# Second half of the first gate network: PSUM bank, its place in the first attention trip, and the ordering around bank 6

A Trainium2 kernel in raw Bass, reviewed for correctness before it was run.

## The reference

~~~python
import numpy as np
import jax
import jax.numpy as jnp
def _softmax(x, axis=-1):
    return jax.nn.softmax(x, axis=axis)
def _gelu(x):
    return jax.nn.gelu(x, approximate=True)
def _silu(x):
    return jax.nn.silu(x)
def _sigmoid(x):
    return jax.nn.sigmoid(x)
def _layernorm(x, axis=-1, eps=1e-05):
    m = jnp.mean(x, axis=axis, keepdims=True)
    v = jnp.var(x, axis=axis, keepdims=True)
    return (x - m) / jnp.sqrt(v + eps)
def _scatter_add(tgt, idx, src, axis=0):
    return tgt.at[idx].add(src)
def _segment_sum(src, seg, n):
    return jax.ops.segment_sum(src, seg, n)
kernel_name = 'mk_adaln_attn_ffn_d1_seqx_r4_7b1700'
def setup_inputs(seed: int=0):
    np.random.seed(seed)
    _w = jnp.asarray
    def _rec_inputs():
        import jax
        import jax.numpy as jnp
        _rk = jax.random.key(seed)
        x = -0.0003929 + 0.9999 * jax.random.normal(jax.random.fold_in(_rk, 1), (64, 64, 256), jnp.float32)
        _lenS = 64 - jax.random.randint(jax.random.fold_in(_rk, 7), (64,), 0, max(1, 64 // 4) + 1, jnp.int32)
        _lenS2 = 64 - jax.random.randint(jax.random.fold_in(_rk, 8), (64,), 0, max(1, 64 // 4) + 1, jnp.int32)
        itok_B_0_2 = jax.random.randint(jax.random.fold_in(_rk, 11), (64,), 0, 3, jnp.int32)
        return (x, itok_B_0_2)
    x, itok_B_0_2 = _rec_inputs()
    def _L0_cond_setup():
        import jax, jax.numpy as jnp
        import numpy as np
        D_MODEL = 256
        D_FF = 1024
        N_EXPERTS = 5
        BATCH = 8
        SEQ = 512
        def _gated_ffn(x, wi0, wi1, wo):
            g = jax.nn.gelu(x @ wi0, approximate=True)
            l = x @ wi1
            return g * l @ wo
        key = jax.random.key(seed)
        ks = jax.random.split(key, 12)
        s = 0.02
        inp = {'hidden_states': jax.random.normal(ks[0], (BATCH, SEQ, D_MODEL), jnp.float32), 'type_label': jax.random.randint(ks[1], (BATCH,), 0, N_EXPERTS, jnp.int32), 'Wi0': jax.random.normal(ks[2], (N_EXPERTS, D_MODEL, D_FF), jnp.float32) * s, 'Wi1': jax.random.normal(ks[3], (N_EXPERTS, D_MODEL, D_FF), jnp.float32) * s, 'Wo': jax.random.normal(ks[4], (N_EXPERTS, D_FF, D_MODEL), jnp.float32) * s, 'sWi0': jax.random.normal(ks[5], (D_MODEL, D_FF), jnp.float32) * s, 'sWi1': jax.random.normal(ks[6], (D_MODEL, D_FF), jnp.float32) * s, 'sWo': jax.random.normal(ks[7], (D_FF, D_MODEL), jnp.float32) * s, 'g0': jax.random.normal(ks[8], (2 * D_MODEL, D_MODEL), jnp.float32) * s, 'g1': jax.random.normal(ks[9], (D_MODEL, 2), jnp.float32) * s}
        return inp
    _L0_cond_all = _L0_cond_setup()
    _L0_cond_in = {k: v for k, v in _L0_cond_all.items() if k in ('Wi0', 'Wi1', 'Wo', 'sWi0', 'sWi1', 'sWo', 'g0', 'g1')}
    del _L0_cond_all
    def _L0_attn_setup():
        import jax, jax.numpy as jnp
        import numpy as np
        import math
        HIDDEN = 256
        HEADS = 16
        HEAD_DIM = HIDDEN // HEADS
        B, S = (2, 512)
        def _xavier(key, shape):
            fan_in, fan_out = (shape[1], shape[0])
            limit = math.sqrt(6.0 / (fan_in + fan_out))
            return jax.random.uniform(key, shape, jnp.float32, -limit, limit)
        key = jax.random.key(seed)
        ks = jax.random.split(key, 5)
        x = jax.random.normal(ks[0], (B, S, HIDDEN), jnp.float32)
        Wq = _xavier(ks[1], (HIDDEN, HIDDEN))
        Wk = _xavier(ks[2], (HIDDEN, HIDDEN))
        Wv = _xavier(ks[3], (HIDDEN, HIDDEN))
        Wo = _xavier(ks[4], (HIDDEN, HIDDEN))
        bq = jnp.zeros((HIDDEN,), jnp.float32)
        bk = jnp.zeros((HIDDEN,), jnp.float32)
        bv = jnp.zeros((HIDDEN,), jnp.float32)
        bo = jnp.zeros((HIDDEN,), jnp.float32)
        return {'x': x, 'Wq': Wq, 'bq': bq, 'Wk': Wk, 'bk': bk, 'Wv': Wv, 'bv': bv, 'Wo': Wo, 'bo': bo}
    _L0_attn_all = _L0_attn_setup()
    _L0_attn_in = {k: v for k, v in _L0_attn_all.items() if k in ('Wq', 'bq', 'Wk', 'bk', 'Wv', 'bv', 'Wo', 'bo')}
    del _L0_attn_all
    def _L0_cond2_setup():
        import jax, jax.numpy as jnp
        import numpy as np
        B, S, D, F, E = (8, 256, 256, 1024, 4)
        def _dense(x, wi, wo):
            return jax.nn.relu(x @ wi) @ wo
        key = jax.random.key(seed)
        ks = jax.random.split(key, 10)
        scale = 0.02
        return {'hidden_states': jax.random.normal(ks[0], (B, S, D), jnp.float32), 'type_idx': jax.random.randint(ks[1], (B,), 0, 3, jnp.int32), 'expert_wi': jax.random.normal(ks[2], (E, D, F), jnp.float32) * scale, 'expert_wo': jax.random.normal(ks[3], (E, F, D), jnp.float32) * scale, 'share_wi': jax.random.normal(ks[4], (3, D, F), jnp.float32) * scale, 'share_wo': jax.random.normal(ks[5], (3, F, D), jnp.float32) * scale, 'gate_vecs': jnp.array([[0.22, 0.22, 0.2, 0.2], [0.2, 0.22, 0.22, 0.2], [0.2, 0.2, 0.22, 0.22]], jnp.float32), 'gate_w1': jax.random.normal(ks[6], (4 * D, D), jnp.float32) * scale, 'gate_w2': jax.random.normal(ks[7], (D, 4), jnp.float32) * scale}
    _L0_cond2_all = _L0_cond2_setup()
    _L0_cond2_in = {k: v for k, v in _L0_cond2_all.items() if k in ('expert_wi', 'expert_wo', 'share_wi', 'share_wo', 'gate_vecs', 'gate_w1', 'gate_w2')}
    del _L0_cond2_all
    def _L0_ffn_setup():
        import jax, jax.numpy as jnp
        import numpy as np
        N_EMBD = 256
        N_EXPERTS = 8
        TOP_K = 2
        CAPACITY_FACTOR = 1.25
        key = jax.random.key(seed)
        ks = jax.random.split(key, 8)
        B, T, C, E, H = (8, 512, N_EMBD, N_EXPERTS, 4 * N_EMBD)
        w = lambda k, shape: jax.random.normal(k, shape, jnp.float32) * 0.02
        return {'x': jax.random.normal(ks[0], (B, T, C), jnp.float32), 'rW1': w(ks[1], (C, H)), 'rb1': jnp.zeros((H,), jnp.float32), 'rW2': w(ks[2], (H, H)), 'rb2': jnp.zeros((H,), jnp.float32), 'rW3': w(ks[3], (H, E)), 'rb3': jnp.zeros((E,), jnp.float32), 'eW1': w(ks[4], (E, C, H)), 'eb1': jnp.zeros((E, H), jnp.float32), 'eW2': w(ks[5], (E, H, C)), 'eb2': jnp.zeros((E, C), jnp.float32)}
    _L0_ffn_all = _L0_ffn_setup()
    _L0_ffn_in = {k: v for k, v in _L0_ffn_all.items() if k in ('rW1', 'rb1', 'rW2', 'rb2', 'rW3', 'rb3', 'eW1', 'eb1', 'eW2', 'eb2')}
    del _L0_ffn_all
    return {'x': x, 'itok_B_0_2': itok_B_0_2, 'L0_cond_Wi0': _L0_cond_in['Wi0'], 'L0_cond_Wi1': _L0_cond_in['Wi1'], 'L0_cond_Wo': _L0_cond_in['Wo'], 'L0_cond_sWi0': _L0_cond_in['sWi0'], 'L0_cond_sWi1': _L0_cond_in['sWi1'], 'L0_cond_sWo': _L0_cond_in['sWo'], 'L0_cond_g0': _L0_cond_in['g0'], 'L0_cond_g1': _L0_cond_in['g1'], 'L0_attn_Wq': _L0_attn_in['Wq'], 'L0_attn_bq': _L0_attn_in['bq'], 'L0_attn_Wk': _L0_attn_in['Wk'], 'L0_attn_bk': _L0_attn_in['bk'], 'L0_attn_Wv': _L0_attn_in['Wv'], 'L0_attn_bv': _L0_attn_in['bv'], 'L0_attn_Wo': _L0_attn_in['Wo'], 'L0_attn_bo': _L0_attn_in['bo'], 'L0_cond2_expert_wi': _L0_cond2_in['expert_wi'], 'L0_cond2_expert_wo': _L0_cond2_in['expert_wo'], 'L0_cond2_share_wi': _L0_cond2_in['share_wi'], 'L0_cond2_share_wo': _L0_cond2_in['share_wo'], 'L0_cond2_gate_vecs': _L0_cond2_in['gate_vecs'], 'L0_cond2_gate_w1': _L0_cond2_in['gate_w1'], 'L0_cond2_gate_w2': _L0_cond2_in['gate_w2'], 'L0_ffn_rW1': _L0_ffn_in['rW1'], 'L0_ffn_rb1': _L0_ffn_in['rb1'], 'L0_ffn_rW2': _L0_ffn_in['rW2'], 'L0_ffn_rb2': _L0_ffn_in['rb2'], 'L0_ffn_rW3': _L0_ffn_in['rW3'], 'L0_ffn_rb3': _L0_ffn_in['rb3'], 'L0_ffn_eW1': _L0_ffn_in['eW1'], 'L0_ffn_eb1': _L0_ffn_in['eb1'], 'L0_ffn_eW2': _L0_ffn_in['eW2'], 'L0_ffn_eb2': _L0_ffn_in['eb2']}
def reference(x, itok_B_0_2, L0_cond_Wi0, L0_cond_Wi1, L0_cond_Wo, L0_cond_sWi0, L0_cond_sWi1, L0_cond_sWo, L0_cond_g0, L0_cond_g1, L0_attn_Wq, L0_attn_bq, L0_attn_Wk, L0_attn_bk, L0_attn_Wv, L0_attn_bv, L0_attn_Wo, L0_attn_bo, L0_cond2_expert_wi, L0_cond2_expert_wo, L0_cond2_share_wi, L0_cond2_share_wo, L0_cond2_gate_vecs, L0_cond2_gate_w1, L0_cond2_gate_w2, L0_ffn_rW1, L0_ffn_rb1, L0_ffn_rW2, L0_ffn_rb2, L0_ffn_rW3, L0_ffn_rb3, L0_ffn_eW1, L0_ffn_eb1, L0_ffn_eW2, L0_ffn_eb2):
    import jax
    import jax.numpy as jnp
    def _L0_cond_ref(hidden_states, type_label, Wi0, Wi1, Wo, sWi0, sWi1, sWo, g0, g1):
        import jax, jax.numpy as jnp
        import numpy as np
        D_MODEL = 256
        D_FF = 1024
        N_EXPERTS = 5
        BATCH = 8
        SEQ = 512
        def _gated_ffn(x, wi0, wi1, wo):
            g = jax.nn.gelu(x @ wi0, approximate=True)
            l = x @ wi1
            return g * l @ wo
        share_out = _gated_ffn(hidden_states, sWi0, sWi1, sWo)
        wi0 = Wi0[type_label]
        wi1 = Wi1[type_label]
        wo = Wo[type_label]
        hg = jax.nn.gelu(jnp.einsum('bsd,bdf->bsf', hidden_states, wi0), approximate=True)
        hl = jnp.einsum('bsd,bdf->bsf', hidden_states, wi1)
        expert_out = jnp.einsum('bsf,bfd->bsd', hg * hl, wo)
        gate_in = jnp.concatenate([expert_out[:, 0], share_out[:, 0]], axis=-1)
        weights = jax.nn.softmax(jax.nn.relu(gate_in @ g0) @ g1, axis=-1)
        w0 = weights[:, 0][:, None, None]
        w1 = weights[:, 1][:, None, None]
        return expert_out * w0 + share_out * w1
    def _L0_attn_ref(x, Wq, bq, Wk, bk, Wv, bv, Wo, bo):
        import jax, jax.numpy as jnp
        import numpy as np
        import math
        HIDDEN = 256
        HEADS = 16
        HEAD_DIM = HIDDEN // HEADS
        B, S = (2, 512)
        def _xavier(key, shape):
            fan_in, fan_out = (shape[1], shape[0])
            limit = math.sqrt(6.0 / (fan_in + fan_out))
            return jax.random.uniform(key, shape, jnp.float32, -limit, limit)
        b, s, d = x.shape
        h, hd = (HEADS, HEAD_DIM)
        q = (x @ Wq.T + bq).reshape(b, s, h, hd).transpose(0, 2, 1, 3)
        k = (x @ Wk.T + bk).reshape(b, s, h, hd).transpose(0, 2, 1, 3)
        v = (x @ Wv.T + bv).reshape(b, s, h, hd).transpose(0, 2, 1, 3)
        scores = jnp.einsum('bhqd,bhkd->bhqk', q, k) / math.sqrt(hd)
        causal = jnp.tril(jnp.ones((s, s), bool))
        scores = jnp.where(causal, scores, -jnp.inf)
        attn = jax.nn.softmax(scores, axis=-1)
        out = jnp.einsum('bhqk,bhkd->bhqd', attn, v)
        out = out.transpose(0, 2, 1, 3).reshape(b, s, d)
        return out @ Wo.T + bo
    def _L0_cond2_ref(hidden_states, type_idx, expert_wi, expert_wo, share_wi, share_wo, gate_vecs, gate_w1, gate_w2):
        import jax, jax.numpy as jnp
        import numpy as np
        B, S, D, F, E = (8, 256, 256, 1024, 4)
        def _dense(x, wi, wo):
            return jax.nn.relu(x @ wi) @ wo
        s0 = _dense(hidden_states, share_wi[0], share_wo[0])
        s1 = _dense(hidden_states, share_wi[1], share_wo[1])
        s2 = _dense(hidden_states, share_wi[2], share_wo[2])
        idx_a = type_idx
        idx_b = type_idx + 1
        out_a = jnp.einsum('bsf,bfd->bsd', jax.nn.relu(jnp.einsum('bsd,bdf->bsf', hidden_states, expert_wi[idx_a])), expert_wo[idx_a])
        out_b = jnp.einsum('bsf,bfd->bsd', jax.nn.relu(jnp.einsum('bsd,bdf->bsf', hidden_states, expert_wi[idx_b])), expert_wo[idx_b])
        p = jax.nn.softmax(gate_vecs / 0.1, axis=-1)
        wa = p[type_idx, idx_a][:, None, None]
        wb = p[type_idx, idx_b][:, None, None]
        expert_out = out_a * wa + out_b * wb
        gi = jnp.concatenate([expert_out[:, 0], s0[:, 0], s1[:, 0], s2[:, 0]], axis=-1)
        g = jax.nn.softmax(jax.nn.relu(gi @ gate_w1) @ gate_w2, axis=-1)
        out = expert_out * g[:, 0, None, None] + s0 * g[:, 1, None, None] + s1 * g[:, 2, None, None] + s2 * g[:, 3, None, None]
        return out
    def _L0_ffn_ref(x, rW1, rb1, rW2, rb2, rW3, rb3, eW1, eb1, eW2, eb2):
        import jax, jax.numpy as jnp
        import numpy as np
        N_EMBD = 256
        N_EXPERTS = 8
        TOP_K = 2
        CAPACITY_FACTOR = 1.25
        B, T, C = x.shape
        E = rb3.shape[0]
        k = TOP_K
        capacity = int(T / E * CAPACITY_FACTOR)
        h = jax.nn.relu(x @ rW1 + rb1)
        h = jax.nn.relu(h @ rW2 + rb2)
        scales = jax.nn.softmax(h @ rW3 + rb3, axis=-1)
        topk_scales, topk_experts = jax.lax.top_k(scales, k)
        e_flat = topk_experts.reshape(B, T * k)
        onehot = jax.nn.one_hot(e_flat, E, dtype=jnp.int32)
        pos_excl = jnp.cumsum(onehot, axis=1) - onehot
        pos = jnp.take_along_axis(pos_excl, e_flat[..., None], axis=-1)[..., 0]
        keep = pos < capacity
        pos_c = jnp.where(keep, pos, capacity)
        b_idx = jnp.broadcast_to(jnp.arange(B)[:, None], (B, T * k))
        x_rep = jnp.repeat(x, k, axis=1)
        dispatched = jnp.zeros((E, B, capacity, C), x.dtype)
        dispatched = dispatched.at[e_flat, b_idx, pos_c].set(jnp.where(keep[..., None], x_rep, 0.0), mode='drop')
        hh = jax.nn.relu(jnp.einsum('ebnc,ech->ebnh', dispatched, eW1) + eb1[:, None, None, :])
        eout = jnp.einsum('ebnh,ehc->ebnc', hh, eW2) + eb2[:, None, None, :]
        gathered = eout[e_flat, b_idx, pos_c]
        gathered = jnp.where(keep[..., None], gathered, 0.0).reshape(B, T, k, C)
        out = jnp.sum(topk_scales[..., None] * gathered, axis=2)
        return out
    x = x + _L0_attn_ref(_L0_cond_ref(x, itok_B_0_2, L0_cond_Wi0, L0_cond_Wi1, L0_cond_Wo, L0_cond_sWi0, L0_cond_sWi1, L0_cond_sWo, L0_cond_g0, L0_cond_g1), L0_attn_Wq, L0_attn_bq, L0_attn_Wk, L0_attn_bk, L0_attn_Wv, L0_attn_bv, L0_attn_Wo, L0_attn_bo)
    x = x + _L0_ffn_ref(_L0_cond2_ref(x, itok_B_0_2, L0_cond2_expert_wi, L0_cond2_expert_wo, L0_cond2_share_wi, L0_cond2_share_wo, L0_cond2_gate_vecs, L0_cond2_gate_w1, L0_cond2_gate_w2), L0_ffn_rW1, L0_ffn_rb1, L0_ffn_rW2, L0_ffn_rb2, L0_ffn_rW3, L0_ffn_rb3, L0_ffn_eW1, L0_ffn_eb1, L0_ffn_eW2, L0_ffn_eb2)
    return x
_drawn_inputs = setup_inputs
def setup_inputs(seed=0):
    import zlib
    import numpy as np
    out = dict(_drawn_inputs(seed))
    spreads = {'L0_attn_bq': (0.0, 0.1),
     'L0_attn_bk': (0.0, 0.1),
     'L0_attn_bv': (0.0, 0.1),
     'L0_attn_bo': (0.0, 0.1),
     'L0_ffn_rb1': (0.0, 0.1),
     'L0_ffn_rb2': (0.0, 0.1),
     'L0_ffn_rb3': (0.0, 0.1),
     'L0_ffn_eb1': (0.0, 0.1),
     'L0_ffn_eb2': (0.0, 0.1)}
    factors = {}
    for name, (base, spread) in spreads.items():
        noise = np.random.default_rng([zlib.crc32(name.encode()), seed]).standard_normal(out[name].shape)
        drawn = base * np.exp(spread * noise) if base else spread * noise
        out[name] = jnp.asarray(drawn.astype(out[name].dtype))
    for name, factor in factors.items():
        out[name] = (out[name] * factor).astype(out[name].dtype)
    return out
~~~

## The kernel before

This version failed with a data race:

~~~text
PsumBankConflict: PSUM bank conflict (core 0): DVE READ(ps) and the earlier PE WRITE(ps) both use PSUM bank 7, partitions 0-31, and nothing orders them: the earlier instruction is PE instruction #3853 and engine DVE is only synchronized with PE instructions through #3840. Two engines may not access one 2048-byte PSUM bank within the same 32-partition quadrant at the same time, reads included and whether or not their bytes overlap (here partitions 0-63 on PE and 0-31 on DVE): the bank is one single-ported RAM per partition and the hardware does not arbitrate. On trn2 the NEFF runs to completion and NRT reports TRAINIUM_NC_ERROR_TYPE_PSUM_COLLISION (NRT_EXEC_COMPLETED_WITH_ERR, code 1004), a colliding read can return corrupted data and a colliding Activation or DVE write is mostly dropped; measured for every pairing of a PE write, an Activation read or write and a DVE read or write in one block, clean across quadrants and across banks. Order the two with a semaphore wait, or put them on different banks. (neuron-cc's scheduler fences such pairs, in a pass concourse does not run; Tile serializes the accesses to each PSUM bank.)
Prior Instruction I-10013 :  PE Matmult wait:S[mx]>=4 out=[dt.float32@ps_set+3584:[[4096, 64], [1, 128]]] in=[dt.bfloat16@identb_set:[[128, 128], [1, 128]], dt.bfloat16@small_set+64:[[464, 128], [1, 64]]] start_tensor_calc=True stop_tensor_calc=True tile_size=(128, 64) tile_position=(0, 0)  update:S[turn_mm]++1
[cut]
~~~

Parts that the change does not touch are left out, as marked.

~~~python
import numpy as np
import concourse.bass as bass
from concourse import mybir
from contextlib import ExitStack
F32, F16, BF16, I32, U32, U8 = (mybir.dt.float32, mybir.dt.float16, mybir.dt.bfloat16,
                                mybir.dt.int32, mybir.dt.uint32, mybir.dt.uint8)
ALU = mybir.AluOpType
ACT = mybir.ActivationFunctionType
AX = mybir.AxisListType
ds = bass.ds
B, S, D, F = 64, 64, 256, 1024
NT = B * S
KC, FC = D // 128, F // 128
H, HD = 16, 16
TYPES, E2 = 3, 4
NE, CAP = 8, int(S / 8 * 1.25)
GB = 4
CH = GB * S
NFULL = B // GB
CP = CH // 2
NTP = NT + CH
MAT = 2048
SLOT = 2 * MAT
NSLOT = 15
SLOTS = NE * CAP
NA = B // GB
NP = B // 2
FIRST_MOE = 29
TILES = ((0, 1, 2), (3, 4))
PER_E = B * CAP
SX, SW = 4.0, 64.0
SH = SX * SW
SO = SH * SW
SY, SA = 16.0, 16.0
SQ = SY * SA
SZ = 8.0
SR = SZ * SW
SEO, SCW = 64.0, 16.0
MASKED = -1e30
C_SHARE = (0, 1, 2)
C_EXP = 5
E_SHARE = ((3, 4), (1, 2), (13, 14))
E_EXP = 5
ATTN_W = 0
R_W1, R_W2 = 0, (3, 4, 1, 2)
MOE_W = ((13, 14), (10, 0))
ATTN_WORK = 5
FIRST_SLOTS = (3, 4, 13)
HID_SLOT = 14
SHIFT_SLOT = 14
H1_SLOT, H2_SLOT, ZSRC_SLOT = 5, 7, 13
GATE_AT = 12
GATE1_AT = 5
HB = B // 2
XE_SLOT, CT_SLOT = 5, 11
UNITS = 8 * KC * 2
EBF_SLOT = 1
def build(nc, a):
    ctx = ExitStack()
    with ctx:
        def sb(name, shape, dt):
            return ctx.enter_context(nc.sbuf_tensor(name, shape, dt))
        def sem(name):
            return ctx.enter_context(nc.semaphore(name))
        def scratch(name, shape, dt):
            return nc.dram_tensor(name, shape, dt, kind="Internal").ap()
# ... lines 67 to 86 left out
        gate_in = sb("gate_in", [128, 4, KC, B + GB], F32)
        gates = sb("gates", [128, B, 4], F32)
        bias = sb("bias", [128, 8 + 16 + 64], F32)
        outb = misc[:, 0:1024].rearrange("p (m n) -> p m n", m=2)
# ... lines 91 to 93 left out
        ps = ctx.enter_context(nc.psum_tensor("ps", [128, 8, 512], F32))
# ... lines 95 to 131 left out
        prob = misc[:, 2560:4608].rearrange("p (r n) -> p r n", r=2)
        selt = region(SHIFT_SLOT, 4096, BF16).rearrange("p (r j e k) -> p r j e k", r=2, j=8, e=2)
        def vp(j):
            return ps[j * 64:(j + 1) * 64, 6, :].rearrange("p (g d) -> p g d", d=HD)
# ... lines 136 to 143 left out
        bv2 = small[:, 123:125].bitcast(F16).rearrange("p (k h) -> p k h", k=KC)
        bv_sum = small[:, 125:127]
        sel_row = small[0:64, 128:160]
        h1 = region(H1_SLOT, 16384, F16).rearrange("p (f h n) -> p f h n", f=FC, h=2)
# ... lines 148 to 177 left out
        egt = misc[:, 1280:1280 + 2 * 384].rearrange("p (u n) -> p u n", u=2)
        ab = bias[:, 0:8].rearrange("p (w k) -> p w k", w=4)
        rb1, rb2 = bias[:, 8:16], bias[:, 16:24]
        eb1 = bias[:, 24:88]
# ... lines 182 to 186 left out
        starts, nchunks = small[:, 216:219], small[:, 220:223]
        gsum, tmp3 = small[:, 224:227], small[:, 228:231]
        scr = misc[:, 256:512]
        ones = misc[:, 0:128]
        batch_oh = misc[0:B, 128:192]
        gate_w1 = misc[:, 4608:6656].rearrange("p (k n) -> p k n", k=4 * KC)
        gate_w2 = misc[:, 2488:2496].rearrange("p (k j) -> p k j", k=2)
        gate_w2c = misc[:, 2440:2444].rearrange("p (k j) -> p k j", k=2)
        gate_hid = misc[0:64, 2048:2304]
        gate_hid_t = misc[:, 2304:2432].rearrange("p (k n) -> p k n", k=2)
        gate_soft, gate_mx, gate_diag = misc[0:64, 2432:2436], misc[0:64, 2436:2437], misc[0:64, 2048:2304]
        T_START, T_OFFC, T_OFFE, T_POS, T_PERM = 0, 20, 40, 64, 84
        cshare_d = scratch("cshare_d", [128, KC, NTP], F32)
        cexp_d = scratch("cexp_d", [128, KC, NTP], F32)
        parts_d = scratch("parts_d", [2 * NE, 128, 2, MAT], F16)
        x1_d = scratch("x1_d", [128, B, KC, S], F32)
        src_d = [scratch(f"src{j}_d", [128, KC, NTP], F32) for j in range(4)]
        s = {n: sem(n) for n in (
            "iotas", "dve", "small_in", "bias_in", "order_oh", "order_mm", "soft_sub", "soft_exp",
            "perm", "consts",
            "w_first_in0", "w_first_in1", "w_first_in2", "w_first_hi", "w_first_lo", "w_in0", "w_in1", "w_hi", "w_ready", "x_half", "x_in0", "x_in1", "x_hi", "x_lo",
            "gw_in", "gate_mm", "gate_rdy", "gates", "qbd_zero", "vbd_zero", "bv_mm", "norm_bias", "selt",
            "exsh_in0", "exsh_in1", "y_make", "y_hi", "y_lo", "qk_mm", "qk_hi", "qk_lo", "kpar", "qbd_in", "sa_mm",
            "mx", "turn_mm", "shift", "st_mm", "exp", "p_lo", "pv_mm", "norm", "rs_wide", "den_out", "o_hi", "o_lo",
            "v_mm", "v_hi", "v_lo", "wo_mm", "xin_in", "xb", "x1", "x1_hi", "x1_lo", "x1_out",
            "z_in0", "z_in1", "zchain", "z_sum", "z_hi", "z_lo", "r_mm", "r_hi", "r_lo", "l_mm", "lpart",
            "w3_in", "w3",
            "oh", "pos_mm", "slot_oh", "d01", "zt_mm", "zt", "dp_mm", "xe_hi", "xe_lo", "ct_mm", "ct",
            "mw_lo", "mw_st0", "mw_st1", "mw_in0", "mw_in1",
            "eb2_in", "m_mm", "m_hi", "m_lo", "m_out", "ev", "eo_hi", "eo_lo", "eo_st0", "eo_st1", "eo_st2", "eo_st3", "eo_st4",
            "eo_sp0", "eo_sp1", "eo_sp2", "eo_sp3", "eo_sp4",
            "x1_in0", "x1_in1", "x1_in2", "x1_in3", "fin_mm", "fin", "fin_st", "fin_sp")}
        class FfnPass:
            def __init__(self, name, iters, n, gated, dynamic, two_experts, slots, need_w, out_d, feat, follows=None):
                self.name, self.iters, self.n, self.gated = name, iters, n, gated
                self.dynamic, self.two_experts, self.slots, self.need_w = dynamic, two_experts, slots, need_w
                self.out_d, self.feat = out_d, feat
                self.lead = 2 if gated and n == 512 else 3
                self.i0 = 0
                if follows is None:
                    self.l1, self.hi, self.h, self.l2, self.ev, self.feat_done, self.st = (
                        sem(f"{name}_{x}") for x in ("l1", "hi", "hidden", "l2", "evac", "feat", "store"))
                else:
# ... lines 230 to 265 left out
        SPLIT = ((0, 0), (0, 1), (1, 0))
# ... lines 267 to 270 left out
        def weighted(engine, buf, b0, nb, j):
            b4 = buf.rearrange("p k (b n) -> p k b n", b=nb)
            g = gates[:, ds(b0, nb), j:j + 1].rearrange("p b j -> p (b j)").unsqueeze(1).unsqueeze(3)
            return engine.tensor_tensor(b4, b4, g.to_broadcast([128, KC, nb, S]), ALU.mult)
        loads = []
        for t in range(TYPES):
            loads += [(a[n][t], C_EXP + 3 * t + i, SW, (s["w_first_lo"], 3) if t == 2 and i == 2 else None) for i, n in enumerate(("c_wi0", "c_wi1", "c_wo"))]
        loads += [(a["e_swi"][0], E_SHARE[0][0], SW, None), (a["e_swo"][0], E_SHARE[0][1], SW, None)]
        loads += [(a["a_w"], ATTN_W, SA, (cs.l2, 2 * cs.iters))]
        loads += [(a["e_swi"][1], E_SHARE[1][0], SW, None), (a["e_swo"][1], E_SHARE[1][1], SW, None)]
        loads += [(a["e_swi"][2], E_SHARE[2][0], SW, (ce.l2, ce.nl2)), (a["e_swo"][2], E_SHARE[2][1], SW, None)]
# ... lines 282 to 289 left out
        PREP = {"cs": (0, 9, 6, 1), "ce": (9, 5, 2, 4), "s0": (14, 8, 4, 1), "s1": (22, 5, 4, 2), "s2": (27, 2, 4, 4)}
# ... lines 291 to 318 left out
        FIRST_PLACES, LAST_PLACES = range(0, 5), range(5, 10)
        PLACES_SP = (FIRST_PLACES,) * 3 + (range(0, 0),) * 2
        PLACES_POOL = (LAST_PLACES,) * 3 + (range(0, 6),) * 2
        PLACES_ACT = range(6, 10)
# ... lines 323 to 331 left out
        def _(pool):
# ... lines 333 to 347 left out
            pool.wait_ge(s["w_ready"], 14)
            nc.gpsimd.memset(qbd_flat[0], 0.0).then_inc(s["qbd_zero"], 1)
            def y_sum(c):
                pool.wait_ge(s["gates"], 1 if c * GB < HB else 2)
                pool.wait_ge(s[f"exsh_in{c % 2}"], 32 * (c // 2 + 1))
                exc, shc = sources(c)
# ... lines 354 to 366 left out
            pool.wait_ge(ce.l2, ce.nl2)
            nc.gpsimd.memset(qbd_flat[1], 0.0).then_inc(s["qbd_zero"], 1)
            nc.gpsimd.memset(vbd_all, 0.0).then_inc(s["vbd_zero"], 1)
            def x1_low(c):
                pool.wait_ge(s["x1_hi"], c + 1)
# ... lines 372 to 411 left out
        def _(sp):
# ... lines 413 to 435 left out
            def stores(p):
# ... lines 437 to 478 left out
                elif p is ce:
# ... lines 480 to 488 left out
                    store(7, 0, 14)
                    sp.wait_ge(s["qbd_zero"], 1)
                    q_blocks(0)
                    store(7, 1, 15)
# ... lines 493 to 503 left out
            sp.wait_ge(s["x_lo"], 8)
            sp.dma_start(misc[:, 4608:5632], a["c_g0"]).then_inc(s["gw_in"], 16)
            sp.dma_start(misc[:, 2440:2444], a["c_g1"]).then_inc(s["gw_in"], 16)
            stores(ce)
            def xin_load(c):
# ... lines 509 to 517 left out
            for i in range(0, NA + 2):
                if i + 1 < NA:
                    if i == 0:
                        sp.wait_ge(s["qbd_zero"], 2)
                    q_blocks(i + 1)
                if 4 <= i + 3 < NA:
# ... lines 524 to 527 left out
                if 0 <= i - 2:
                    x1_store(i - 2)
            sp.wait_ge(s["gates"], 2)
            sp.dma_start(misc[:, 4608:6656], a["e_g1"]).then_inc(s["gw_in"], 16)
            sp.dma_start(misc[:, 2488:2496], a["e_g2"]).then_inc(s["gw_in"], 16)
            sp.dma_start(misc[:, 2496:2560], a["r_w3"]).then_inc(s["w3_in"], 16)
            def z_load(k, u):
# ... lines 535 to 567 left out
        def _(pe):
# ... lines 569 to 575 left out
            def carry(place):
                for reg, value in zip(carried, place):
                    pe.reg_mov(reg, value)
            def gate_first(turn, kc_in, b0, nb, bank):
                pe.wait_ge(s["gw_in"], 32 if turn <= 2 else 64)
                for k in range(kc_in):
                    last = mm(ps[0:nb, bank, D:2 * D], gate_in[:, k // KC, k % KC, b0:b0 + nb], gate_w1[:, k, :],
                              start=(k == 0), stop=(k == kc_in - 1))
                last.then_inc(s["gate_mm"], 1)
            def gate_turn(turn, nb, bank):
                pe.wait_ge(s["gate_rdy"], turn * 3 - 2)
                for k in range(2):
                    last = nc.tensor.transpose(ps[:, bank, D + k * 64:D + k * 64 + nb], gate_hid[0:nb, k * 128:(k + 1) * 128],
                                               ident[0:nb, 0:nb])
                last.then_inc(s["gate_mm"], 1)
            def gate_second(turn, n_out, nb, bank):
                pe.wait_ge(s["gate_rdy"], turn * 3 - 1)
                for k in range(2):
                    last = mm(ps[0:nb, bank, D:D + n_out], gate_hid_t[:, k, 0:nb],
                              (gate_w2c if turn <= 2 else gate_w2)[:, k, :], start=(k == 0), stop=(k == 1))
                last.then_inc(s["gate_mm"], 1)
            def gate_spread(turn, n_out, nb, bank):
                pe.wait_ge(s["gate_rdy"], turn * 3)
                mm(ps[:, bank, D:D + nb * n_out], ones64[0:nb, :], gate_diag[0:nb, 0:nb * n_out], start=True, stop=True
                   ).then_inc(s["gate_mm"], 1)
            def wide_products(dst, w, m, data):
                for k in range(KC):
# ... lines 603 to 610 left out
            def value_bias():
                for m in range(2):
                    for wp in range(2):
                        col = (m * 2 + wp) * 2
                        for k in range(KC):
                            last = mm(ps[:, 6, col:col + 2], w16(ATTN_W, wp, (3 * KC + k) * D + m * 128), bv2[:, k, :],
                                      start=(k == 0), stop=(k == KC - 1))
                last.then_inc(s["bv_mm"], 1)
            def ffn(p):
                if p is cs:
# ... lines 621 to 689 left out
                def body(i, lastone, pair=None, to_pair=False):
# ... lines 691 to 699 left out
                    for st in range(n_st):
# ... lines 701 to 705 left out
                        if p is ee and isinstance(i, int):
                            if (i, st) == (GATE_AT, 6):
                                pe.wait_ge(ee.feat_done, GATE_AT)
                                gate_first(3, 8, 0, HB, st % 4)
                            if (i, st) == (GATE_AT, 13):
                                gate_turn(3, HB, st % 4)
                            if (i, st) == (GATE_AT + 1, 4):
                                gate_second(3, 4, HB, st % 4)
                            if (i, st) == (GATE_AT + 1, 14):
                                gate_spread(3, 4, HB, st % 4)
                        if p is ce and isinstance(i, int):
                            if (i, st) == (GATE1_AT, 9):
                                pe.wait_ge(ce.feat_done, 2 * GATE1_AT)
                                pe.wait_ge(ce.ev, 2 * GATE1_AT + 1)
                                gate_first(1, 4, 0, HB, 4)
                            if (i, st) == (GATE1_AT, 11):
                                gate_turn(1, HB, 5)
                            if (i, st) == (GATE1_AT, 13):
                                gate_second(1, 2, HB, 4)
                            if (i, st) == (GATE1_AT + 1, 3):
                                pe.wait_ge(ce.ev, 2 * GATE1_AT + 2)
                                gate_spread(1, 2, HB, 6)
                            if (i, st) == (7, 10):
                                pe.wait_ge(s["w_ready"], 12)
# ... lines 730 to 800 left out
            def shift_and_mask(c, r):
                pe.wait_ge(s["shift"], c + 1)
                for m in range(2):
                    for b2 in range(2):
                        for hpp in range(2):
                            last = mm(turned(r, m, b2, 2 * hpp, 2 * hpp + 2),
                                      selt[:, r, b2 * 4 + m * 2 + hpp, :, :].rearrange("p e k -> p (e k)"),
                                      shift[:, :].rearrange("p (g n) -> p g n", g=2),
                                      start=False, stop=True, skip_group_check=True)
# ... lines 810 to 842 left out
                    for k in range(KC):
                        for j, (yp, wp) in enumerate(SPLIT):
                            for par in range(2):
                                last = mm(ps[par * 64:par * 64 + 64, 6, b * 128:(b + 1) * 128],
                                          y_of(c)[:, yp, k, tokens(b)],
                                          w16(ATTN_W, wp, (2 * KC + k) * D + par * 128),
                                          start=(k == 0 and j == 0), stop=(k == KC - 1 and j == 2))
                last.then_inc(s["v_mm"], 1)
            def output_product(c):
                for m in range(2):
                    last = wide_products(ps[:, 6, m * CH:(m + 1) * CH], 3, m, lambda xp, k: oh_[:, xp, k, :])
                last.then_inc(s["wo_mm"], 1)
            for i in range(0, NA + 2):
                here, ahead = 0 <= i < NA, i + 1 < NA
                if here:
                    pe.wait_ge(s["qbd_in"], 64 * (i + 1))
                    pe.wait_ge(s["kpar"], i + 1)
                    scores(i, 0)
                    scores(i, 1)
                if i == 0:
                    pe.wait_ge(ce.feat_done, ce.nfeat)
                    gate_first(2, 4, HB, HB, 7)
                if ahead:
                    pe.wait_ge(s["y_lo"], i + 2)
                    if i == 0:
                        pe.wait_ge(ce.ev, ce.nev)
                    if i - 2 >= 0:
                        pe.wait_ge(s["norm"], 2 * (i - 1))
                    projection(i + 1, 0)
                if i == 0:
                    gate_turn(2, HB, 7)
                if 0 <= i - 1 < NA:
                    denominators(i - 1)
                if ahead:
                    projection(i + 1, 1)
                if i == 0:
                    gate_second(2, 2, HB, 7)
                if here:
                    scores_turned(i, 0)
                    pe.wait_ge(s["mx"], 4 * i + 4)
                    if i >= 1:
                        pe.wait_ge(s["norm"], 2 * i - 1)
                    mm(ps[0:64, 7, 0:128], mxb, identb[:, :], start=True, stop=True).then_inc(s["turn_mm"], 1)
                    scores_turned(i, 1)
                    if i == 0:
                        pe.wait_ge(s["selt"], 2)
                    shift_and_mask(i, 0)
                    shift_and_mask(i, 1)
                if i == 0:
                    gate_spread(2, 2, HB, 7)
                if 0 <= i - 1 < NA:
                    normalisers_turned(i - 1)
                if 0 <= i - 2 < NA:
                    pe.wait_ge(s["o_lo"], i - 1)
                    pe.wait_ge(s["v_lo"], min(i, NA))
                    output_product(i - 2)
                if 0 <= i - 1 < NA:
                    pe.wait_ge(s["qk_lo"], 2 * min(i + 2, NA))
                    probs_v(i - 1)
                if here:
                    if i == 0:
                        pe.wait_ge(s["norm_bias"], 1)
                    if i >= 2:
                        pe.wait_ge(s["x1"], i - 1)
                    v_product(i)
            for p in es:
                ffn(p)
            ffn(ee)
            def router_in(c, f):
                if f >= 4:
                    pe.wait_ge(s["r_lo"], c * 16 + (f - 3))
                for k in range(KC):
                    for n, (wp, xp) in enumerate(SPLIT):
                        last = mm(ps[:, f % 4, :], w16(R_W1, wp, k * F + f * 128), xh[:, xp, k, ds(c * 512, 512)],
                                  start=(k == 0 and n == 0), stop=(k == KC - 1 and n == 2))
                last.then_inc(s["r_mm"], 1)
            def router_mid(c, fo):
                if fo >= 2:
                    pe.wait_ge(s["r_lo"], c * 16 + (8 + fo - 1))
                for k in range(FC):
                    if fo == 0:
                        pe.wait_ge(s["r_lo"], c * 16 + (k + 1))
                    for n, (wp, xp) in enumerate(SPLIT):
# ... lines 926 to 964 left out
            def router(c, previous):
                pe.wait_ge(s["z_lo"], c * 2 + 2)
                for f in range(FC):
                    router_in(c, f)
                    if not previous and f == 4:
                        pe.wait_ge(ee.feat_done, ee.nfeat)
                        gate_first(4, 8, HB, HB, 6)
                if previous:
                    router_out(c - 1)
                for fo in range(FC):
                    router_mid(c, fo)
                    if not previous and fo == 0:
                        gate_turn(4, HB, 6)
                    if not previous and fo == 2:
                        gate_second(4, 4, HB, 6)
                    if not previous and fo == 4:
                        gate_spread(4, 4, HB, 6)
                    if fo == 1:
                        turn_z(c, 0)
# ... lines 984 to 1070 left out
        def _(act):
# ... lines 1072 to 1111 left out
            def qk_high(c, w, dst):
                act.wait_ge(s["qk_mm"], c * 2 + (w + 1))
                for m in range(KC):
                    last = fn(dst[:, 0, m, :], ps[:, 4 + w, m * CH:(m + 1) * CH], ACT.Identity, bias=ab[:, w, m:m + 1])
                last.then_inc(s["qk_hi"], 1)
            def z_parts(k, u):
# ... lines 1118 to 1192 left out
            act.wait_ge(ce.h, 16 * (ce.iters - 1) + ce.last_steps)
            fn(selt[0:64].rearrange("p r j e k -> p (r j e) k"), sel_row.unsqueeze(2).to_broadcast([64, 32, S]), ACT.Copy
               ).then_inc(s["selt"], 1)
            fn(selt[64:128].rearrange("p r j e k -> p (r j e) k"),
               ident[64:128, 64:128].unsqueeze(1).to_broadcast([64, 32, S]), ACT.Copy).then_inc(s["selt"], 1)
            def exponentials(c, r):
                act.wait_ge(s["st_mm"], 2 * c + r + 1)
                if c >= 1:
                    act.wait_ge(s["p_lo"], 2 * c - 1 + r)
                src = ps[:, 2 * r:2 * r + 2, :].rearrange("p m n -> p (m n)")
                fn(pt[:, c % 2, r, 0].rearrange("p m g b n -> p (m g b n)"), src, ACT.Exp, scale=0.25 / (SQ * SQ))
                fn(prob[:, r, :], src, ACT.Exp, scale=0.25 / (SQ * SQ)).then_inc(s["exp"], 1)
            def o_high(c):
                act.wait_ge(s["norm"], 2 * c + 2)
# ... lines 1207 to 1214 left out
            for i in range(0, NA + 2):
                if 0 <= i - 2 < NA:
                    o_high(i - 2)
                if 0 <= i - 1 < NA:
                    if i == 1:
                        act.wait_ge(s["vbd_zero"], 1)
                    v_high(i - 1)
                if i + 1 < NA:
# ... lines 1223 to 1353 left out
        def _(dve):
# ... lines 1355 to 1496 left out
            def bias_scale():
                dve.wait_ge(s["bias_in"], 32)
                link(v.tensor_scalar(bias[:, 0:6], bias[:, 0:6], SQ, None, ALU.mult))
                link(v.tensor_copy(bv2[:, :, 0], ab[:, 2, :]))
                v.tensor_tensor(bv2[:, :, 1], ab[:, 2, :], bv2[:, :, 0], ALU.subtract)
                v.tensor_scalar(bias[:, 8:88], bias[:, 8:88], SR, None, ALU.mult).then_inc(s["consts"], 1)
            def weight_low(i, q):
# ... lines 1504 to 1508 left out
            def piece_low(n):
# ... lines 1510 to 1514 left out
                if q == 3:
                    dve.wait_ge(s["mw_lo"], n + 1)
                    dve.sem_inc(s["w_ready"], 1)
            def gate_relu(turn, nb, bank):
                dve.wait_ge(s["gate_mm"], turn * 4 - 3)
                v.tensor_scalar(gate_hid[0:nb], ps[0:nb, bank, D:2 * D], 0.0, None, ALU.max).then_inc(s["gate_rdy"], 1)
            def gate_turned(turn, nb, bank):
                dve.wait_ge(s["gate_mm"], turn * 4 - 2)
                v.tensor_copy(gate_hid_t[:, :, 0:nb], ps[:, bank, D:D + 128].rearrange("p (k n) -> p k n", k=2)[:, :, 0:nb]
                              ).then_inc(s["gate_rdy"], 1)
            def gate_logits(turn, n_out, nb, bank):
                dve.wait_ge(s["gate_mm"], turn * 4 - 1)
                link(v.reduce_max(gate_mx[0:nb], ps[0:nb, bank, D:D + n_out], AX.X))
                v.tensor_scalar(gate_soft[0:nb, 0:n_out], ps[0:nb, bank, D:D + n_out], gate_mx[0:nb, 0:1], None, ALU.subtract
                                ).then_inc(s["soft_sub"], 1)
            def gate_weights(turn, n_out, nb):
# ... lines 1531 to 1535 left out
                v.scalar_tensor_tensor(gate_diag[0:nb, 0:nb * n_out].rearrange("p (b j) -> p b j", j=n_out),
                                       ident[0:nb, 0:nb].unsqueeze(2).to_broadcast([nb, nb, n_out]), gate_mx[0:nb, 0:1],
                                       gate_soft[0:nb, 0:n_out].unsqueeze(1).to_broadcast([nb, nb, n_out]),
                                       ALU.mult, ALU.mult).then_inc(s["gate_rdy"], 1)
            def gate_out(turn, n_out, b0, nb, bank):
                dve.wait_ge(s["gate_mm"], turn * 4)
                v.tensor_copy(gates[:, b0:b0 + nb, 0:n_out], ps[:, bank, D:D + nb * n_out].rearrange("p (b j) -> p b j", j=n_out)
                              ).then_inc(s["gates"], 1)
            def qk_low(c, w, dst):
                dve.wait_ge(s["qk_hi"], c * 2 + (w + 1))
                for m in range(KC):
                    last = v.scalar_tensor_tensor(dst[:, 1, m, :], ps[:, 4 + w, m * CH:(m + 1) * CH],
                                                  ab[:, w, m:m + 1], dst[:, 0, m, :], ALU.add, ALU.subtract)
                last.then_inc(s["qk_lo"], 1)
            def k_parity(c):
                dve.wait_ge(s["qk_lo"], 2 * c + 2)
                for e in range(2):
                    last = v.tensor_scalar(kpar[c % 2].rearrange("p h m b e n -> p (h m b) e n")[:, :, e, :],
                                           kh.rearrange("p h k (b n) -> p (h k b) n", b=GB), par_mask[:, e:e + 1], None, ALU.mult)
                last.then_inc(s["kpar"], 1)
            def output_bias():
                dve.wait_ge(s["bv_mm"], 1)
                link(v.reduce_sum(bv_sum, ps[:, 6, 0:8].rearrange("p (m n) -> p m n", m=2), AX.X))
                v.scalar_tensor_tensor(ab[:, 3, :], bv_sum, 1 / (SQ * SA), ab[:, 3, :], ALU.mult, ALU.add
                                       ).then_inc(s["norm_bias"], 1)
            def z_weigh(k, u, j):
                if j == 0:
                    dve.wait_ge(s[f"z_in{u}"], (k - u) * 32 + 64)
                    if isinstance(k, int) and k == 0:
                        dve.wait_ge(s["gates"], 3)
                last = weighted(v, zsrcs[:, u, j, :, :], k * GB, GB, j)
                if j == 3:
                    last.then_inc(s["zchain"], 1)
            def z_add(k, u):
                zsrc = zsrcs[:, u]
                dve.wait_ge(s["zchain"], k * 2 + 1)
                v.tensor_tensor(zsrc[:, 0:2, :, :].rearrange("p j k n -> p j (k n)"),
                                zsrc[:, 0:2, :, :].rearrange("p j k n -> p j (k n)"),
                                zsrc[:, 2:4, :, :].rearrange("p j k n -> p j (k n)"), ALU.add).then_inc(s["zchain"], 1)
            def z_total(k, u):
                zsrc = zsrcs[:, u]
                dve.wait_ge(s["zchain"], k * 2 + 2)
                v.tensor_tensor(zsrc[:, 0, :, :], zsrc[:, 0, :, :], zsrc[:, 1, :, :], ALU.add).then_inc(s["z_sum"], 1)
            def z_low(k, u):
                dve.wait_ge(s["z_hi"], k + 1)
                cols = ds(k * CH, CH)
# ... lines 1582 to 1588 left out
            def ffn(p):
                def hidden(i, st):
                    bank, col = p.bank(st, 1 if p.gated else 0)
                    src, n = ps[:, bank, col:col + p.n], (i + p.i0) * 16 + (st + 1)
                    if p is ee:
                        dve.wait_ge(p.hi, n)
                        if (i, st) == (GATE_AT, 10):
                            gate_relu(3, HB, st % 4)
                        if (i, st) == (GATE_AT + 1, 1):
                            gate_turned(3, HB, st % 4)
                        if (i, st) == (GATE_AT + 1, 8):
                            gate_logits(3, 4, HB, st % 4)
                        if (i, st) == (GATE_AT + 2, 2):
                            gate_out(3, 4, 0, HB, st % 4)
                    if p.gated:
                        dve.wait_ge(p.g, n)
# ... lines 1605 to 1647 left out
                def body(i, first, lastone):
                    for st in range(p.last_steps if lastone else 16):
# ... lines 1650 to 1670 left out
                        if p is ce:
                            if (i, st) == (GATE1_AT, 10):
                                gate_relu(1, HB, 4)
                            if (i, st) == (GATE1_AT, 12):
                                gate_turned(1, HB, 5)
                            if (i, st) == (GATE1_AT, 14):
                                gate_logits(1, 2, HB, 4)
                            if (i, st) == (GATE1_AT + 1, 1):
                                gate_weights(1, 2, HB)
                            if (i, st) == (GATE1_AT + 1, 4):
                                gate_out(1, 2, 0, HB, 6)
                            if i == 7 and st in (13, 14):
                                qk_low(0, st - 13, (qh, kh)[st - 13])
# ... lines 1684 to 1704 left out
                    body(i, False, False)
                body(p.iters - 1, False, True)
                evacuate(p.iters - 1, p.last_steps // FC - 1)
                feature(p.iters - 1, p.last_steps // FC - 1)
            ffn(cs)
            ffn(ce)
            def probs_low(c, r):
                dve.wait_ge(s["exp"], 2 * c + r + 1)
                part = lambda h: pt[:, c % 2, r, h].rearrange("p m g b n -> p (m g b n)")
                v.tensor_tensor(part(1), prob[:, r, :], part(0), ALU.subtract).then_inc(s["p_lo"], 1)
            def row_max(c, r):
                dve.wait_ge(s["sa_mm"], 2 * c + r + 1)
                v.reduce_max(mx[:, r * 16:(r + 1) * 16], ps[:, 2 * r:2 * r + 2, :].rearrange("p a (h n) -> p (a h) n", n=S),
                             AX.X).then_inc(s["mx"], 1)
            for i in range(0, NA + 2):
                if 0 <= i - 1 < NA:
                    probs_low(i - 1, 1)
                if 0 <= i < NA:
                    row_max(i, 0)
                    row_max(i, 1)
                if i == 0:
                    gate_relu(2, HB, 7)
                if 0 <= i - 1 < NA:
                    dve.wait_ge(s["pv_mm"], 2 * (i - 1) + 1)
                    v.reciprocal(rs, ps[:, 7, 0:32]).then_inc(s["norm"], 1)
                if 0 <= i < NA:
                    dve.wait_ge(s["mx"], 4 * i + 2)
                    v.tensor_copy(mxb[:, 0:32], mx).then_inc(s["mx"], 1)
                    dve.wait_ge(s["mx"], 4 * i + 3)
                    v.tensor_tensor(mxb[:, 32:64], mx, mxb[:, 0:32], ALU.subtract).then_inc(s["mx"], 1)
                if i == 0:
                    gate_turned(2, HB, 7)
                if i + 1 < NA:
                    qk_low(i + 1, 0, qh)
                if i == 0:
                    gate_logits(2, 2, HB, 7)
                if 0 <= i - 2 < NA:
                    dve.wait_ge(s["o_hi"], i - 1)
                    v.tensor_tensor(oh_[:, 1, :, :], o_f, oh_[:, 0, :, :], ALU.subtract).then_inc(s["o_lo"], 1)
                if 0 <= i - 1 < NA:
                    dve.wait_ge(s["v_hi"], i)
                    for j in range(2):
                        last = v.tensor_tensor(vb(1, j), vp(j), vb(0, j), ALU.subtract)
                    last.then_inc(s["v_lo"], 1)
                if i + 1 < NA:
                    qk_low(i + 1, 1, kh)
                    k_parity(i + 1)
                if i == 0:
                    gate_weights(2, 2, HB)
                if 0 <= i - 2 < NA:
                    dve.wait_ge(s["wo_mm"], i - 1)
                    dve.wait_ge(s["xb"], i - 1)
                    if i >= 3:
                        dve.wait_ge(s["x1_lo"], i - 2)
                        dve.wait_ge(s["x1_out"], 32 * (i - 2))
                    v.scalar_tensor_tensor(x1.rearrange("p k n -> p (k n)"), ps[:, 6, :], 1 / (SQ * SA),
                                           xin.rearrange("p k n -> p (k n)"), ALU.mult, ALU.add).then_inc(s["x1"], 1)
                if 0 <= i < NA:
                    probs_low(i, 0)
                if i == 0:
                    gate_out(2, 2, HB, HB, 7)
                if 0 <= i - 1 < NA:
                    dve.wait_ge(s["pv_mm"], 2 * i)
                    dve.wait_ge(s["den_out"], i)
                    v.tensor_tensor(o_f.rearrange("p k n -> p (k n)"), ps[:, 4, :], rden, ALU.mult).then_inc(s["norm"], 1)
            for p in es:
                ffn(p)
            ffn(ee)
            def z_make(c, u):
                k = c * 2 + u
                for j in range(4):
                    z_weigh(k, u, j)
                z_add(k, u)
                z_total(k, u)
                z_low(k, u)
            def over_e(x):
                return x.unsqueeze(2).to_broadcast([128, 4, NE])
            m1 = top8[:, :, 0:1].rearrange("p t e -> p (t e)")
            flat = lambda x: x.rearrange("p t e -> p (t e)")
            per_slot = lambda x: flat(x).unsqueeze(2).to_broadcast([128, 4 * NE, CAP])
            def logits(c):
                dve.wait_ge(s["l_mm"], c + 1)
# ... lines 1787 to 1831 left out
            def router(c):
                for st in range(16):
# ... lines 1834 to 1837 left out
                    if c == 0 and st == 5:
                        gate_relu(4, HB, 6)
                    if c == 0 and st == 8:
                        gate_turned(4, HB, 6)
                    if c == 0 and st == 10:
                        gate_logits(4, 4, HB, 6)
                    if c == 0 and st == 11:
                        gate_weights(4, 4, HB)
                    if c == 0 and st == 13:
                        gate_out(4, 4, HB, HB, 6)
                    if c > 0 and st == 7:
                        logits(c - 1)
# ... lines 1850 to 1913 left out
_NAMES = ("itok", "gv", "bias", "rb3", "x", "c_swi0", "c_swi1", "c_swo", "c_wi0", "c_wi1", "c_wo", "c_g0", "c_g1",
          "a_w", "e_wi", "e_wo", "e_swi", "e_swo", "e_g1", "e_g2", "r_w1", "r_w2", "r_w3", "m_w1", "m_w2", "eb2")
def kernel(**inputs):
# ... lines 1917 to 1947 left out
    for n in _NAMES:
        arr = np.ascontiguousarray(arrays[n])
        feeds[f"in_{n}"] = arr
        a[n] = nc.dram_tensor(f"in_{n}", arr.shape, mybir.dt.from_np(arr.dtype), kind="ExternalInput").ap()
    a["out"] = nc.dram_tensor("out_x", (B, 128, KC * S), F32, kind="ExternalOutput").ap()
# ... lines 1953 to 1956 left out
~~~

## The change

The gate network for the second 32 batches of the first conditional layer runs inside trip 0 of the attention loop. This version moves its four products from PSUM bank 7, which the transposed row maxima also use, to bank 6, which is idle until the first value product. The gate's last product and its read-out move earlier in the trip. The first value product now waits for the finished gates, and that wait also covers the earlier bias read, so the `norm_bias` semaphore is dropped.

~~~diff
--- before.py
+++ after.py
@@ -204,9 +204,9 @@
         s = {n: sem(n) for n in (
             "iotas", "dve", "small_in", "bias_in", "order_oh", "order_mm", "soft_sub", "soft_exp",
             "perm", "consts",
             "w_first_in0", "w_first_in1", "w_first_in2", "w_first_hi", "w_first_lo", "w_in0", "w_in1", "w_hi", "w_ready", "x_half", "x_in0", "x_in1", "x_hi", "x_lo",
-            "gw_in", "gate_mm", "gate_rdy", "gates", "qbd_zero", "vbd_zero", "bv_mm", "norm_bias", "selt",
+            "gw_in", "gate_mm", "gate_rdy", "gates", "qbd_zero", "vbd_zero", "bv_mm", "selt",
             "exsh_in0", "exsh_in1", "y_make", "y_hi", "y_lo", "qk_mm", "qk_hi", "qk_lo", "kpar", "qbd_in", "sa_mm",
             "mx", "turn_mm", "shift", "st_mm", "exp", "p_lo", "pv_mm", "norm", "rs_wide", "den_out", "o_hi", "o_lo",
             "v_mm", "v_hi", "v_lo", "wo_mm", "xin_in", "xb", "x1", "x1_hi", "x1_lo", "x1_out",
             "z_in0", "z_in1", "zchain", "z_sum", "z_hi", "z_lo", "r_mm", "r_hi", "r_lo", "l_mm", "lpart",
@@ -860,37 +860,36 @@
                     scores(i, 0)
                     scores(i, 1)
                 if i == 0:
                     pe.wait_ge(ce.feat_done, ce.nfeat)
-                    gate_first(2, 4, HB, HB, 7)
+                    gate_first(2, 4, HB, HB, 6)
                 if ahead:
                     pe.wait_ge(s["y_lo"], i + 2)
                     if i == 0:
                         pe.wait_ge(ce.ev, ce.nev)
                     if i - 2 >= 0:
                         pe.wait_ge(s["norm"], 2 * (i - 1))
                     projection(i + 1, 0)
                 if i == 0:
-                    gate_turn(2, HB, 7)
+                    gate_turn(2, HB, 6)
                 if 0 <= i - 1 < NA:
                     denominators(i - 1)
                 if ahead:
                     projection(i + 1, 1)
                 if i == 0:
-                    gate_second(2, 2, HB, 7)
+                    gate_second(2, 2, HB, 6)
                 if here:
                     scores_turned(i, 0)
                     pe.wait_ge(s["mx"], 4 * i + 4)
                     if i >= 1:
                         pe.wait_ge(s["norm"], 2 * i - 1)
                     mm(ps[0:64, 7, 0:128], mxb, identb[:, :], start=True, stop=True).then_inc(s["turn_mm"], 1)
                     scores_turned(i, 1)
                     if i == 0:
+                        gate_spread(2, 2, HB, 6)
                         pe.wait_ge(s["selt"], 2)
                     shift_and_mask(i, 0)
                     shift_and_mask(i, 1)
-                if i == 0:
-                    gate_spread(2, 2, HB, 7)
                 if 0 <= i - 1 < NA:
                     normalisers_turned(i - 1)
                 if 0 <= i - 2 < NA:
                     pe.wait_ge(s["o_lo"], i - 1)
@@ -900,9 +899,9 @@
                     pe.wait_ge(s["qk_lo"], 2 * min(i + 2, NA))
                     probs_v(i - 1)
                 if here:
                     if i == 0:
-                        pe.wait_ge(s["norm_bias"], 1)
+                        pe.wait_ge(s["gates"], 2)
                     if i >= 2:
                         pe.wait_ge(s["x1"], i - 1)
                     v_product(i)
             for p in es:
@@ -1555,10 +1554,9 @@
                 last.then_inc(s["kpar"], 1)
             def output_bias():
                 dve.wait_ge(s["bv_mm"], 1)
                 link(v.reduce_sum(bv_sum, ps[:, 6, 0:8].rearrange("p (m n) -> p m n", m=2), AX.X))
-                v.scalar_tensor_tensor(ab[:, 3, :], bv_sum, 1 / (SQ * SA), ab[:, 3, :], ALU.mult, ALU.add
-                                       ).then_inc(s["norm_bias"], 1)
+                v.scalar_tensor_tensor(ab[:, 3, :], bv_sum, 1 / (SQ * SA), ab[:, 3, :], ALU.mult, ALU.add)
             def z_weigh(k, u, j):
                 if j == 0:
                     dve.wait_ge(s[f"z_in{u}"], (k - u) * 32 + 64)
                     if isinstance(k, int) and k == 0:
@@ -1722,9 +1720,9 @@
                 if 0 <= i < NA:
                     row_max(i, 0)
                     row_max(i, 1)
                 if i == 0:
-                    gate_relu(2, HB, 7)
+                    gate_relu(2, HB, 6)
                 if 0 <= i - 1 < NA:
                     dve.wait_ge(s["pv_mm"], 2 * (i - 1) + 1)
                     v.reciprocal(rs, ps[:, 7, 0:32]).then_inc(s["norm"], 1)
                 if 0 <= i < NA:
@@ -1732,13 +1730,13 @@
                     v.tensor_copy(mxb[:, 0:32], mx).then_inc(s["mx"], 1)
                     dve.wait_ge(s["mx"], 4 * i + 3)
                     v.tensor_tensor(mxb[:, 32:64], mx, mxb[:, 0:32], ALU.subtract).then_inc(s["mx"], 1)
                 if i == 0:
-                    gate_turned(2, HB, 7)
+                    gate_turned(2, HB, 6)
                 if i + 1 < NA:
                     qk_low(i + 1, 0, qh)
                 if i == 0:
-                    gate_logits(2, 2, HB, 7)
+                    gate_logits(2, 2, HB, 6)
                 if 0 <= i - 2 < NA:
                     dve.wait_ge(s["o_hi"], i - 1)
                     v.tensor_tensor(oh_[:, 1, :, :], o_f, oh_[:, 0, :, :], ALU.subtract).then_inc(s["o_lo"], 1)
                 if 0 <= i - 1 < NA:
@@ -1750,8 +1748,9 @@
                     qk_low(i + 1, 1, kh)
                     k_parity(i + 1)
                 if i == 0:
                     gate_weights(2, 2, HB)
+                    gate_out(2, 2, HB, HB, 6)
                 if 0 <= i - 2 < NA:
                     dve.wait_ge(s["wo_mm"], i - 1)
                     dve.wait_ge(s["xb"], i - 1)
                     if i >= 3:
@@ -1760,10 +1759,8 @@
                     v.scalar_tensor_tensor(x1.rearrange("p k n -> p (k n)"), ps[:, 6, :], 1 / (SQ * SA),
                                            xin.rearrange("p k n -> p (k n)"), ALU.mult, ALU.add).then_inc(s["x1"], 1)
                 if 0 <= i < NA:
                     probs_low(i, 0)
-                if i == 0:
-                    gate_out(2, 2, HB, HB, 7)
                 if 0 <= i - 1 < NA:
                     dve.wait_ge(s["pv_mm"], 2 * i)
                     dve.wait_ge(s["den_out"], i)
                     v.tensor_tensor(o_f.rearrange("p k n -> p (k n)"), ps[:, 4, :], rden, ALU.mult).then_inc(s["norm"], 1)
~~~

## The check

The check is the build for the chip, then a run in the instruction-level simulator with its race detector on. The run must end, and the outputs must be finite and agree with the reference within bounds. The ways it can end:

A. it passes
B. a data race: two accesses to the same memory (SBUF, PSUM or DRAM) that nothing orders, a PSUM bank conflict among them
C. a semaphore race: a wait that different increments can meet, or an increment or clear that is not ordered with a wait and can change what the wait sees
D. deadlock or hang: instructions wait on each other for ever, whether the build finds the cycle, the simulator stops, or the run times out
E. NaN or inf turns up in an output or on the way
F. wrong values: finite, but they differ from the reference by more than the check allows
G. a read of memory that was never written or still holds another tile's data, or an access out of bounds
H. the build refuses the kernel: no space, an operand or instruction that the hardware rules do not allow, or a check of the builder such as low-precision accumulation
I. the chip stops the program with an error

## The review, before the run

**Old conflict, bank 7.** The row-maximum product `mm(ps[0:64, 7, 0:128], mxb, ...)` waits only for `mx >= 4`. DVE signals that before `gate_logits`, so the old logits read was unordered with it. Every turn-2 call on PE and DVE now names bank 6. In trip 0 bank 7 holds only the row maxima.

**Bank 6 in trip 0, PE writes against DVE reads.** Turn 1 leaves `gate_mm` = 4 and `gate_rdy` = 3.
- `gate_first` raises `gate_mm` to 5. `gate_relu` waits for 5, reads, and raises `gate_rdy` to 4.
- `gate_turn` waits for 4 and raises `gate_mm` to 6. `gate_turned` reads and raises `gate_rdy` to 5.
- `gate_second` waits for 5 and raises `gate_mm` to 7. `gate_logits` reads twice, and `gate_weights` raises `gate_rdy` to 6.
- `gate_spread` waits for 6, which follows both logits reads in DVE order, and raises `gate_mm` to 8. `gate_out` reads and raises `gates` to 2.
- `v_product(0)` waits on `pe.wait_ge(s["gates"], 2)` before it overwrites the bank.

Every write therefore follows the previous read. Between these steps PE touches banks 0-3 (scores), 4-5 (projection) and 7. No other visible trip-0 access uses bank 6.

**Entry into bank 6.** `value_bias` writes columns 0-7 and `output_bias` reads them on DVE. `gate_first` does not sit behind a bias semaphore, and using columns 256-511 does not help. The Trainium skill's PSUM page makes the bank and quadrant the unit of conflict, not the address.

The cover is `pe.wait_ge(ce.feat_done, ce.nfeat)`. The DVE attention loop is fully visible and does not call `output_bias`, so the call lies inside `ffn(ce)`. That function ends with `evacuate(...)` and `feature(...)`. The last feature increment thus follows both the bias read and the last evacuation. This assumes `feature` raises `feat_done` from DVE, which its place in the DVE code supports.

**Removed semaphore.** The visible uses of `norm_bias` are its name, one increment and one wait, and all three are gone. `ab[:, 3, :]` is still written before `gate_out` on the same engine. Any reader ordered through PE's value product gets the same or stronger ordering from `gates`.

**Accumulation bits.** Each `start=True` in bank 6 clears bits over the bank. The bias groups are closed and already read by then, and the first value group starts afresh, so no partial sum is lost.

**Deadlock.** PE now needs `gate_rdy` 6 before `shift_and_mask(0, 0)`. DVE reaches `gate_weights` after `qk_low(1, 1)` and `k_parity(1)`, whose input `projection(1, 1)` is issued earlier on PE. `gate_out` needs only `gate_spread`, which comes after `scores_turned(0, 1)`; `mx` has already reached 4.

The remaining link is the exponential on ACT between `soft_sub` and `soft_exp`. If ACT issued it, or `qk_high(1, 1)`, after `exponentials(0, 0)`, there would be a cycle, because those exponentials wait for `st_mm`, which comes after `gate_spread`. That code is hidden. DVE asks for `qk_low(1, 1)` and `gate_weights` before `probs_low(0, 0)`, which suggests ACT has the safe order. This is the place that deserves the least trust.

**Scratch memory.** The gate buffers that turn 2 uses in `misc` lie in columns 2048-2444, apart from `gate_w1`, which starts at 4608, and `prob` takes 2560-4607. The gate now finishes earlier, so no lifetime grows.

**Other consumers of `gates`.** Pool's `y_sum` needs 2 only for chunks 8 and up, and SP's load needs 2 after its loop. Both are met earlier than before.

**Later code.** The previous run stopped early in attention, so it gave no evidence about turns 3 and 4. Turn 3's banks agree on both engines: steps 6/10, 13/1, 4/8 and 14/2 modulo 4 give 2, 1, 0, 2. Turn 4 uses bank 6 in the router, and its counts of 13 to 16 match its waits. The bank that `turn_z` writes is hidden.

**Numerics.** Operands, shapes and dtypes are unchanged.

Chances: A 0.68, B 0.12, C 0.02, D 0.09, E 0.01, F 0.04, G 0.02, H 0.01, I 0.01.

Forecast: A

## The result

The version passed the check. It also gave the right result on a Trainium2 chip.

## Why

The earlier run decides what was wrong before. Its tool text names a PE write of `ps_set+3584`, and 7 × 512 = 3584, so this is the start of bank 7. The write waits for `S[mx]>=4`. Since the loop waits for `4 * i + 4`, that is trip 0, the product `mm(ps[0:64, 7, 0:128], mxb, identb[:, :], ...)`.

On DVE, `mx` gets two increments from `row_max`, one from the copy and one from the subtraction, so the increment that brings it to 4 precedes `gate_logits` in DVE's program order. The conflicting DVE read covers partitions 0-31. `gate_relu` and `gate_logits` both read `ps[0:nb, ...]` with `nb` = 32, but only `gate_logits` comes after the fourth `mx` increment. The row maxima could therefore be written while the logits were read. The columns differ (0-127 against 256-257), but the message says that overlap of bytes does not matter.

In the changed version every turn-2 call that takes a bank, on both engines, names bank 6, so in trip 0 the gate no longer shares a bank with the row maxima.

**Inside the gate.** Turn 1 leaves `gate_mm` at 4 and `gate_rdy` at 3. Turn 2 alternates strictly.
- `gate_relu` waits for `gate_mm` 5 and raises `gate_rdy` to 4, which `gate_turn` awaits.
- `gate_turned` waits for 6 and raises `gate_rdy` to 5, which `gate_second` awaits.
- `gate_logits` waits for 7, and `gate_weights` later raises `gate_rdy` to 6, which `gate_spread` awaits.
- `gate_out` waits for 8 and raises `gates` to 2.

Each of the gate's PE writes into bank 6 after `gate_first` thus follows the previous DVE read of it.

**Leaving bank 6.** `v_product(0)` writes bank 6, and `pe.wait_ge(s["gates"], 2)` now stands before it. Since `gate_out` makes that increment, its read is complete. The old wait on `norm_bias` covered the bias read and the write of `ab[:, 3, :]`, but not `gate_out`. Had it stayed as the only wait, no visible line would have held the value product behind `gate_out`, and the same kind of conflict could have arisen in bank 6 (not run).

**Entering bank 6.** `pe.wait_ge(ce.feat_done, ce.nfeat)` precedes `gate_first`. In the DVE code the call `evacuate(...)` stands before the last `feature(...)` of the pass. The calls of `output_bias` and the body of `feature` are not visible. The clean run confirms that the bias read is ordered, but not by which increment.

**Progress.** On PE, `gate_spread` now stands ahead of `shift_and_mask(0, 0)`. On DVE, `gate_weights` stands after `k_parity(1)` and ahead of `probs_low(0, 0)`. `gate_weights` thus does not sit behind DVE's wait for the exponentials, which need the masked scores. The projections that `qk_low` needs are issued on PE before `gate_second`. Had `gate_weights` stood after `probs_low(0, 0)`, PE would have waited at `gate_spread` for `gate_weights`, while DVE waited at `probs_low` for exponentials that need the later `shift_and_mask` (not run). The run ended, so ACT's unseen order closes no cycle.

**The dropped semaphore.** `ab[:, 3, :]` is still written on DVE, in program order before `gate_out`. The run shows that its readers remain ordered.

**Not settled.** No run keeps the old places of `gate_spread` and `gate_out` together with bank 6. With those places, PE's `gate_spread` would still come before `v_product(0)`, and no visible line would close a cycle. Whether the move was needed is therefore not shown.

## On a chip

This version also gave the right result on a Trainium2 chip, so nothing is open for that run. In general, the Trainium skill's PSUM page says a collision depends on accesses overlapping in time and that a read near the edge of the overlap can return wrong data without the error, so one clean chip run alone does not prove the ordering. Here the ordering rests on the waits in the code and on the race detector.

## The review in hindsight

The forecast was right. The deciding step was to treat bank 6 as one shared unit and to count `gate_mm` from 5 to 8 and `gate_rdy` from 4 to 6 through turn 2, then to close the exit with `pe.wait_ge(s["gates"], 2)`. The old conflict was also located correctly, at the logits read against the row-maximum product.

One inference went further than the code: "so the call lies inside `ffn(ce)`". The visible attention loop, together with the old `norm_bias` wait before `v_product(0)`, shows only that `output_bias` is called no later than the end of `ffn(ce)`. That weaker statement is enough for the argument, because the final `feature` follows in DVE order either way.

The review put its doubt on ACT's order between the gate's exponential, `qk_high(1, 1)` and `exponentials(0, 0)`. Part of that code is left out, and the run shows the order is sound.

## What to carry to other kernels

When a computation moves to another PSUM bank, check three boundaries: the last access by the bank's previous user, every hand-over between engines inside the moved sequence, and the first access by the next user. Disjoint columns do not help, because the conflict is per bank and 32-partition quadrant. When one wait replaces another, confirm that the new increment follows everything the old one covered; coming later on the same engine is enough for compute instructions, but not by itself for DMAs, which do not complete in the order an engine issues them. When a product moves ahead of other PE work, check that whatever it waits for does not itself wait for that work.
